# A change to a kernel

A Trainium2 kernel in Tile for eight cores. Each change is traced through the code before it is run; then its result is given, and at the end why.

## The inputs

From the reference program:

~~~python
kernel_name = 'mk_cond_resid_d4_seqx_r4_cc8392'
~~~

The reference program's inputs, by name, type and shape, before any split over the cores:

~~~text
x: bfloat16 [2, 1024, 256]
cond_8: bfloat16 [2, 8]
L0_cond_W_base: bfloat16 [256, 256]
L0_cond_b_base: bfloat16 [256]
L0_cond_As: bfloat16 [8, 16, 256]
L0_cond_Bs: bfloat16 [8, 256, 16]
L1_cond_weight: bfloat16 [8, 256, 256]
L1_cond_mask: bfloat16 [256, 256]
L1_cond_bias: bfloat16 [256]
L2_cond_skill_gate: bfloat16 [8, 256, 1024]
L2_cond_skill_up: bfloat16 [8, 256, 1024]
L2_cond_skill_down: bfloat16 [8, 1024, 256]
L2_cond_shared_gate: bfloat16 [256, 1024]
L2_cond_shared_up: bfloat16 [256, 1024]
L2_cond_shared_down: bfloat16 [1024, 256]
L3_cond_W_up: bfloat16 [8, 512, 256]
L3_cond_b_up: bfloat16 [8, 512]
L3_cond_W_gate: bfloat16 [8, 512, 256]
L3_cond_b_gate: bfloat16 [8, 512]
L3_cond_W_down: bfloat16 [8, 256, 512]
L3_cond_b_down: bfloat16 [8, 256]
~~~

## The kernel

This version passes the check below.

~~~python
import concourse.bass as bass
import concourse.tile as tile
from concourse import mybir
from concourse.libnrt import (
    PhysicalAddress,
    get_dma_mask_from_physical,
    logical_to_physical_core_id,
)
BF = mybir.dt.bfloat16
F32 = mybir.dt.float32
U32 = mybir.dt.uint32
ACT = mybir.ActivationFunctionType
OP = mybir.AluOpType
ET = mybir.EngineType
def input_shard_spec():
    return {
        "x": ("core_a", ("core_b", "hbm"), None),
        "cond_8": ("core_a", None),
        "L1_cond_weight": (None, ("core_b", "hbm"), None),
        "L1_cond_mask": (("core_b", "hbm"), None),
    }
CHUNKS = ((0, 128), (128, 64), (192, 64))
def kernel(tc, ins, outs):
    nc = tc.nc
    out = outs[0]
    with (
        tc.sbuf_pool(name="sb", bufs=1) as sb,
        tc.sbuf_pool(name="wk", bufs=3) as wk,
        tc.psum_pool(name="ps", bufs=7) as ps,
        tc.psum_pool(name="pacc", bufs=1) as pacc,
        tc.manual_schedule(engines={ET.PE, ET.Activation, ET.DVE, ET.SP, ET.Pool}),
    ):
        def T(shape, dt, name):
            return sb.tile(shape, dt, name=name)
        def P(name, dt=F32):
            n = 512 if dt == F32 else 1024
            return ps.tile([128, n], dt, name=name, tag="ps")
        mm = lambda o, l, r, start, stop: nc.tensor.matmul(o, lhsT=l, rhs=r, start=start, stop=stop, skip_group_check=True)
        lw = T([128, 4, 256], BF, "lw")
        nc.sync.dma_start(lw[:], ins["L1_cond_weight"].rearrange("(gp g2) o t -> (g2 o) gp t", g2=2))
        condb = T([128, 8], BF, "condb")
        nc.sync.dma_start(condb[:], ins["cond_8"][0, :].partition_broadcast(128))
        ident = T([128, 128], BF, "ident")
        nc.gpsimd.memset(ident[:], 1.0)
        mk = T([64, 256], BF, "mk")
        nc.gpsimd.dma_start(mk[:], ins["L1_cond_mask"][:, :])
        nc.gpsimd.affine_select(
            out=ident[:], in_=ident[:], pattern=[[-1, 128]], compare_op=OP.is_equal, fill=0.0, base=0, channel_multiplier=1
        )
        xs = T([128, 2, 256], BF, "xs")
        nc.gpsimd.dma_start(xs[:], ins["x"][0].rearrange("(t p) c -> p t c", p=128))
        bs = T([128, 2, 8, 16], BF, "bs")
        for k in range(2):
            nc.sync.dma_start(bs[:, k], ins["L0_cond_Bs"][:, k * 128 : (k + 1) * 128, :].rearrange("e p r -> p e r"))
        As = T([128, 256], BF, "As")
        nc.sync.dma_start(As[:], ins["L0_cond_As"].rearrange("e r c -> (e r) c"))
        wb = T([128, 2, 256], BF, "wb")
        nc.sync.dma_start(wb[:], ins["L0_cond_W_base"].rearrange("(k p) c -> p k c", p=128))
        ones = T([128, 512], BF, "ones")
        nc.vector.memset(ones[:], 1.0)
        def bias_row(nm, n, eng):
            t = T([128, n], BF, nm)
            eng.memset(t[:], 0.0)
            return t
        b0 = bias_row("b0", 256, nc.vector)
        nc.sync.dma_start(b0[0:1, :], ins["L0_cond_b_base"][:].unsqueeze(0))
        b1 = bias_row("b1", 256, nc.vector)
        nc.sync.dma_start(b1[0:1, :], ins["L1_cond_bias"][:].unsqueeze(0))
        eblk = T([128, 8], BF, "eblk")
        nc.gpsimd.memset(eblk[:], 2.0)
        for cm, b, st in ((1, 0, -16), (-1, 15, 16)):
            nc.gpsimd.affine_select(
                out=eblk[:], in_=eblk[:], pattern=[[st, 8]], compare_op=OP.is_ge, fill=0.0, base=b, channel_multiplier=cm
            )
        def spin(n, cols=512):
            d = P("spin")
            for _ in range(n):
                mm(d[:, 0:cols], ones[:, 0:128], ones[:, 0:cols], True, True)
        warm = T([1, 1], F32, "warm")
        nc.scalar.activation(warm[:], ones[0:1, 0:1], ACT.Gelu_apprx_tanh)
        istk = T([128, 64], BF, "istk")
        nc.vector.tensor_tensor(istk[:], ident[:, 0:64], ident[:, 64:128], OP.add)
        cstk = T([128, 4], BF, "cstk")
        for h in range(2):
            nc.vector.tensor_copy(
                cstk[h * 64 : (h + 1) * 64, :], condb[h * 64 : (h + 1) * 64, :].rearrange("p (g h) -> p h g", h=2)[:, h, :]
            )
        diag = T([128, 4, 64], BF, "diag")
        nc.vector.tensor_tensor(
            diag[:],
            istk[:].unsqueeze(1).broadcast_to([128, 4, 64]),
            cstk[:].unsqueeze(2).broadcast_to([128, 4, 64]),
            OP.mult,
        )
        spin(5)
        pm = P("pm", BF)
        for t in range(2):
            nc.tensor.transpose(pm[:, t * 64 : (t + 1) * 64], mk[:, t * 128 : (t + 1) * 128], ident[0:64, 0:64])
        mkT = T([128, 128], BF, "mkT")
        nc.scalar.copy(mkT[:], pm[:, 0:128])
        spin(1, 384)
        pwb = P("pwb")
        for gp in range(4):
            for t in range(2):
                mm(pwb[:, t * 64 : (t + 1) * 64], lw[:, gp, t * 128 : (t + 1) * 128], diag[:, gp, :], gp == 0 and t == 0, gp == 3)
        mine = T([128, 64, 2], BF, "mine")
        wq = T([128, 256, 2], BF, "wq")
        mx = T([128, 8], BF, "mx")
        idx = T([128, 8], U32, "idx")
        dlt = T([128, 1], F32, "dlt")
        th = T([128, 1], F32, "th")
        e8 = T([128, 8], F32, "e8")
        condr = T([128, 1], F32, "condr")
        Asx = T([128, 256], BF, "Asx")
        bsT = T([128, 256], BF, "bsT")
        nc.vector.max(mx[:], condb[:])
        nc.vector.max_index(idx[:], mx[:], condb[:])
        nc.vector.tensor_tensor(dlt[:], mx[:, 0:1], mx[:, 1:2], OP.subtract)
        nc.vector.tensor_tensor(e8[:], condb[:], eblk[:], OP.mult)
        nc.vector.tensor_reduce(condr[:], e8[:], axis=mybir.AxisListType.X, op=OP.add)
        nc.vector.tensor_scalar(Asx[:], As[:], condr[:, 0:1], None, OP.mult)
        nc.vector.tensor_tensor(
            mine[:].rearrange("p o t -> p t o"),
            pwb[:, 0:128].rearrange("p (t o) -> p t o", t=2),
            mkT[:].rearrange("p (t o) -> p t o", t=2),
            OP.mult,
        )
        nc.scalar.activation(th[:], dlt[:], ACT.Tanh, scale=0.5)
        def chip(arm):
            return arm.logical % 128 - arm.logical % 8, arm.logical % 8, arm.node_id_4 & 1
        def target(arm, base, rank, node):
            pd = logical_to_physical_core_id(base + rank, node, trn_type="TRN2")
            pa = PhysicalAddress.from_phys(pd)
            return dict(pid=pa.pnc, routing_id=pa.rid, dma_engine_mask=get_dma_mask_from_physical(arm.pa.phys, pd))
        with tc.collective(replica_groups=[list(range(8))], shared_outs=[wq[:]], sems=1, alternate_barrier_sems=True) as cx:
            for arm in tc.SwitchCoreId([ET.Pool], n=256):
                base, r, node = chip(arm)
                for d in range(1, 4):
                    cx.remote_dma(wq[:, (r % 4) * 64 : (r % 4 + 1) * 64, :], mine[:], remote_sem=cx.sems[0], **target(arm, base, (r & 4) + ((r + d) & 3), node))
                nc.gpsimd.tensor_copy(wq[:, (r % 4) * 64 : (r % 4 + 1) * 64, :], mine[:])
                cx.wait_inc(cx.sems[0], 48, acquire=[wq[:]])
        gw, uw, dw = [], [], []
        for e in range(3):
            gw.append(T([128, 2, 1024], BF, f"gw{e}"))
            uw.append(T([128, 2, 1024], BF, f"uw{e}"))
            dw.append(T([128, 8, 256], BF, f"dw{e}"))
        def load_gu(w_t, src, c0, c1):
            nc.sync.dma_start(w_t[:, :, c0:c1], src.rearrange("(k p) i -> p k i", p=128)[:, :, c0:c1])
        def load_d(e, d_s, k0, k1):
            nc.sync.dma_start(dw[e][:, k0:k1], d_s.rearrange("(k p) h -> p k h", p=128)[:, k0:k1])
        def pick(c):
            return nc.sync.value_load(idx[0:1, c : c + 1], min_val=0, max_val=7)
        load_gu(gw[0], ins["L2_cond_shared_gate"], 0, 512)
        r0 = pick(0)
        load_gu(uw[0], ins["L2_cond_shared_up"], 0, 512)
        load_d(0, ins["L2_cond_shared_down"], 0, 4)
        load_gu(gw[0], ins["L2_cond_shared_gate"], 512, 1024)
        load_gu(uw[0], ins["L2_cond_shared_up"], 512, 1024)
        load_d(0, ins["L2_cond_shared_down"], 4, 8)
        r1 = pick(1)
        for e, r in ((1, r0), (2, r1)):
            load_gu(gw[e], ins["L2_cond_skill_gate"][bass.ds(r, 1), :, :].rearrange("o h i -> (o h) i"), 0, 1024)
            load_gu(uw[e], ins["L2_cond_skill_up"][bass.ds(r, 1), :, :].rearrange("o h i -> (o h) i"), 0, 1024)
            load_d(e, ins["L2_cond_skill_down"][bass.ds(r, 1), :, :].rearrange("o i h -> (o i) h"), 0, 8)
        wuT = T([128, 2, 512], BF, "wuT")
        wgT = T([128, 2, 512], BF, "wgT")
        wdT = T([128, 4, 256], BF, "wdT")
        nc.sync.dma_start_transpose(wuT[:], ins["L3_cond_W_up"][bass.ds(r0, 1), :, :].rearrange("o h d -> (o h) d"))
        nc.sync.dma_start_transpose(wgT[:], ins["L3_cond_W_gate"][bass.ds(r0, 1), :, :].rearrange("o h d -> (o h) d"))
        nc.sync.dma_start_transpose(wdT[:], ins["L3_cond_W_down"][bass.ds(r0, 1), :, :].rearrange("o d h -> (o d) h"))
        bias = {}
        bcol = {}
        for nm, src, n in (("bu", "L3_cond_b_up", 512), ("bg", "L3_cond_b_gate", 512), ("bd", "L3_cond_b_down", 256)):
            bias[nm] = bias_row(nm, n, nc.gpsimd)
            nc.sync.dma_start(bias[nm][0:1, :], ins[src][bass.ds(r0, 1), :])
            bcol[nm] = T([128, n // 128], BF, nm + "c")
            nc.sync.dma_start(
                bcol[nm][:], ins[src][bass.ds(r0, 1), :].rearrange("o (c p) -> p (o c)", p=128), allow_slow_non_contiguous=True
            )
        buh = T([128, 4], F32, "buh")
        pb = P("pb", BF)
        for k in range(2):
            nc.tensor.transpose(pb[:, k * 128 : (k + 1) * 128], bs[:, k].rearrange("p e r -> p (e r)"), ident[:])
        nc.vector.tensor_copy(bsT[:], pb[:, 0:256])
        xT = T([128, 2, 256], BF, "xT")
        pt = P("pt", BF)
        for c in range(2):
            for t in range(2):
                nc.tensor.transpose(pt[:, c * 256 + t * 128 : c * 256 + (t + 1) * 128], xs[:, t, c * 128 : (c + 1) * 128], ident[:])
        nc.scalar.copy(xT[:].rearrange("p c t -> p (c t)"), pt[:, 0:512])
        wgt = T([128, 2], F32, "wgt")
        nc.vector.tensor_scalar(wgt[:, 0:1], th[:], 0.5, 0.5, OP.mult, OP.add)
        nc.vector.tensor_scalar(wgt[:, 1:2], th[:], -0.5, 0.5, OP.mult, OP.add)
        weT = T([128, 2, 256], BF, "weT")
        for c in range(2):
            pw = P("pw")
            for k in range(2):
                mm(pw[:, k * 128 : (k + 1) * 128], wb[:, k, c * 128 : (c + 1) * 128], ident[:], k == 0, False)
            mm(pw[:, 0:256], Asx[:, c * 128 : (c + 1) * 128], bsT[:], False, True)
            nc.vector.tensor_copy(weT[:, c, 0:128], pw[:, 0:128])
            nc.scalar.copy(weT[:, c, 128:256], pw[:, 128:256])
        def resid(dst, w_t, src, bias):
            pp = [[P("px") for _ in range(2)] for _ in range(2)]
            for h in range(2):
                for oc in range(2):
                    mm(pp[h][oc][:, 0:128], bias[:, oc * 128 : (oc + 1) * 128], ones[:, 0:128], True, False)
            for h in range(2):
                tk = slice(h * 128, (h + 1) * 128)
                for oc in range(2):
                    p = pp[h][oc][:, 0:128]
                    mm(p, ident[:], src[:, oc, tk], False, False)
                    for c in range(2):
                        mm(p, w_t(c, oc), src[:, c, tk], False, c == 1)
                    (nc.scalar.copy if oc else nc.vector.tensor_copy)(dst[:, oc, tk], p)
        x1 = T([128, 2, 256], BF, "x1")
        resid(x1, lambda c, oc: weT[:, c, oc * 128 : (oc + 1) * 128], xT, b0)
        x2 = T([128, 2, 256], BF, "x2")
        resid(x2, lambda t, oc: wq[:, oc * 128 : (oc + 1) * 128, t], x1, b1)
        acc = pacc.tile([128, 2, 256], F32, name="acc")
        seen = []
        def gate_up(e, c0, n, ibs):
            return gu_act(e, c0, n, ibs, *gu_mm(e, c0, n, ibs))
        def gu_mm(e, c0, n, ibs):
            pg = P("pg")
            pu = P("pu")
            for w_t, p_t in ((gw[e], pg), (uw[e], pu)):
                for j, ib in enumerate(ibs):
                    for hc in range(2):
                        mm(
                            p_t[:, j * n : (j + 1) * n],
                            w_t[:, hc, ib * 128 : (ib + 1) * 128],
                            x2[:, hc, c0 : c0 + n],
                            j == 0 and hc == 0,
                            hc == 1,
                        )
            return pg, pu
        def gu_halves(e, c0, n, ibs):
            pg = P("pg")
            pu = P("pu")
            m = n // 2
            for h in range(2):
                for w_t, p_t in ((gw[e], pg), (uw[e], pu)):
                    for j, ib in enumerate(ibs):
                        for hc in range(2):
                            mm(
                                p_t[:, j * n + h * m : j * n + (h + 1) * m],
                                w_t[:, hc, ib * 128 : (ib + 1) * 128],
                                x2[:, hc, c0 + h * m : c0 + (h + 1) * m],
                                h == 0 and j == 0 and hc == 0,
                                hc == 1,
                            )
            return pg, pu
        def gu_act(e, c0, n, ibs, pg, pu):
            m = n * len(ibs)
            gl = wk.tile([128, 512], BF, name="gl")
            nc.scalar.activation(gl[:, 0:m], pg[:, 0:m], ACT.Gelu_apprx_tanh)
            hid = wk.tile([128, 512], BF, name="hid")
            if e == 0:
                nc.vector.tensor_tensor(hid[:, 0:m], pu[:, 0:m], gl[:, 0:m], OP.mult)
            else:
                nc.vector.scalar_tensor_tensor(hid[:, 0:m], pu[:, 0:m], wgt[:, e - 1 : e], gl[:, 0:m], OP.mult, OP.mult)
            return hid
        def down(e, c0, n, ibs, hid):
            for j, ib in enumerate(ibs):
                for dc in range(2):
                    mm(
                        acc[:, dc, c0 : c0 + n],
                        dw[e][:, ib, dc * 128 : (dc + 1) * 128],
                        hid[:, j * n : (j + 1) * n],
                        not seen,
                        e == 2 and ib == 7,
                    )
                    seen.append(1)
        x3 = T([128, 2, 256], BF, "x3")
        res = [T([n, 256], BF, f"res{i}") for i, (_, n) in enumerate(CHUNKS)]
        def resid3(c0, n):
            nc.vector.tensor_tensor(x3[:, :, c0 : c0 + n], acc[:, :, c0 : c0 + n], x2[:, :, c0 : c0 + n], OP.add)
        us, tt, q, h3 = {}, {}, {}, {}
        for i, (_, n) in enumerate(CHUNKS):
            us[i] = T([128, 4, n], F32, f"us{i}")
            tt[i] = T([128, 4, n], BF, f"tt{i}")
            q[i] = T([128, 4, n], BF, f"q{i}")
            h3[i] = T([128, 4, n], BF, f"h3{i}")
        def proj0(i, w_t):
            c0, n = CHUNKS[i]
            p = P("p3")
            for hb in range(4):
                for dc in range(2):
                    mm(
                        p[:, hb * n : (hb + 1) * n],
                        w_t[:, dc, hb * 128 : (hb + 1) * 128],
                        x3[:, dc, c0 : c0 + n],
                        hb == 0 and dc == 0,
                        dc == 1,
                    )
            return p[:, 0 : 4 * n].rearrange("p (h n) -> p h n", h=4)
        def use_up(i, p):
            for hb in range(4):
                nc.scalar.activation(us[i][:, hb], p[:, hb], ACT.Identity, bias=buh[:, hb : hb + 1], scale=0.5)
            nc.scalar.activation(tt[i][:], us[i][:], ACT.Tanh)
        def use_gate(i, p):
            for hb in range(4):
                nc.vector.scalar_tensor_tensor(q[i][:, hb], p[:, hb], bcol["bg"][:, hb : hb + 1], us[i][:, hb], OP.add, OP.mult)
        def swish(i, hs):
            for sl in hs:
                nc.vector.scalar_tensor_tensor(h3[i][:, sl], tt[i][:, sl], 1.0, q[i][:, sl], OP.add, OP.mult)
        NC = CHUNKS[2][1]
        def bias2():
            pp = []
            for row in ("bu", "bg"):
                p = P("p3")
                for hb in range(4):
                    mm(p[:, hb * NC : (hb + 1) * NC], bias[row][:, hb * 128 : (hb + 1) * 128], ones[:, 0:NC], hb == 0, False)
                pp.append(p)
            return pp
        def proj2(i, pp):
            c0 = CHUNKS[i][0]
            for w_t, p in zip((wuT, wgT), pp):
                for hb in range(4):
                    for dc in range(2):
                        mm(
                            p[:, hb * NC : (hb + 1) * NC],
                            w_t[:, dc, hb * 128 : (hb + 1) * 128],
                            x3[:, dc, c0 : c0 + NC],
                            False,
                            dc == 1,
                        )
        def us_tt(i, pp, hs):
            pu = pp[0][:, 0 : 4 * NC].rearrange("p (h n) -> p h n", h=4)
            for sl in hs:
                nc.scalar.mul(us[i][:, sl], pu[:, sl], 0.5)
            for sl in hs:
                nc.scalar.activation(tt[i][:, sl], pu[:, sl], ACT.Tanh, scale=0.5)
        def q_(i, pp, hs):
            pg = pp[1][:, 0 : 4 * NC].rearrange("p (h n) -> p h n", h=4)
            for sl in hs:
                nc.vector.tensor_tensor(q[i][:, sl], pg[:, sl], us[i][:, sl], OP.mult)
        def final_pre(i, split):
            c0, n = CHUNKS[i]
            pos = [P("po") for _ in range(split)]
            w = 256 // split
            for k, po in enumerate(pos):
                mm(po[0:n, 0:w], ones[:, 0:n], bias["bd"][:, k * w : (k + 1) * w], True, False)
                for m in range(w // 128):
                    dc = k * (w // 128) + m
                    src = x3[:, dc, c0 : c0 + n]
                    mm(po[0:n, m * 128 : (m + 1) * 128], src, ident[:], False, False)
            return pos
        def final(i, pos):
            c0, n = CHUNKS[i]
            w = 256 // len(pos)
            order = [(hb, k) for hb in range(2) for k in range(len(pos))] + [(hb, k) for k in range(len(pos)) for hb in (2, 3)]
            for hb, k in order:
                h = h3[i][:, hb, :]
                mm(pos[k][0:n, 0:w], h, wdT[:, hb, k * w : (k + 1) * w], False, hb == 3)
            for k, po in enumerate(pos):
                ev = nc.vector.tensor_copy if i == 2 and k == 0 else nc.scalar.copy
                ev(res[i][:, k * w : (k + 1) * w], po[0:n, 0:w])
        A, B, C = CHUNKS
        steps = [(0, 0, 256, (2 * k, 2 * k + 1)) for k in range(4)]
        lo, hi, al = range(4), range(4, 8), range(8)
        steps += [(1, *A, lo), (1, *A, hi), (1, *B, al), (2, *A, lo), (2, *A, hi), (2, *B, al)]
        pend = []
        for k, s in enumerate(steps):
            hid = gu_act(*s, *(gu_mm if k else gu_halves)(*s))
            pend.append((*s, hid))
            while len(pend) > (2 if k < 3 else 1):
                down(*pend.pop(0))
        last = pend.pop()
        resid3(*A)
        nc.vector.tensor_scalar(buh[:], bcol["bu"][:], 0.5, None, OP.mult)
        s1, s2 = (1, *C, al), (2, *C, al)
        h1 = gate_up(*s1)
        use_up(0, proj0(0, wuT))
        pg0 = proj0(0, wgT)
        down(*last)
        use_gate(0, pg0)
        resid3(*B)
        swish(0, (slice(0, 2), slice(2, 4)))
        h2 = gate_up(*s2)
        use_up(1, proj0(1, wuT))
        use_gate(1, proj0(1, wgT))
        swish(1, (slice(0, 4),))
        down(*s1, h1)
        final(0, final_pre(0, 1))
        down(*s2, h2)
        resid3(*C)
        ppc = bias2()
        proj2(2, ppc)
        halves = (slice(0, 2), slice(2, 4))
        us_tt(2, ppc, halves)
        q_(2, ppc, halves)
        swish(2, halves)
        final(1, final_pre(1, 1))
        final(2, final_pre(2, 2))
        gat = [T([n, 8, 256], BF, f"gat{i}") for i, (_, n) in enumerate(CHUNKS)]
        out_v = out.rearrange("b (s q) d -> q (b s) d", q=256)
        with tc.collective(
            replica_groups=[list(range(8))], shared_outs=[g[:] for g in gat], sems=3, alternate_barrier_sems=True
        ) as cc:
            for arm in tc.SwitchCoreId([ET.Pool, ET.SP], n=256):
                base, r, node = chip(arm)
                if r:
                    for i in range(3):
                        cc.remote_dma(gat[i][:, r, :], res[i][:], remote_sem=cc.sems[i], **target(arm, base, 0, node))
                else:
                    cc.wait_entry_barrier(synchronizes=[g[:] for g in gat])
                    for i, (c0, n) in enumerate(CHUNKS):
                        nc.gpsimd.tensor_copy(gat[i][:, 0, :], res[i][:])
                        cc.wait_inc(cc.sems[i], 3 * 16 + 4 * 8, acquire=[gat[i][:]])
                        nc.sync.dma_start(out_v[c0 : c0 + n], gat[i][:])
~~~

## The check

Each version is built for the chip and then run in the instruction-level simulator with its race detector on. The run must end, and the outputs must be finite and agree with the reference within bounds. A version can fail by a data race, a semaphore race, a deadlock, NaN or inf, wrong values, a read of memory that it has not written, or a refusal by the build. The simulator fills memory that was never written with NaN and refuses most reads of bytes that still belong to an earlier tile. Tile gives a tile its slot at its first write; tiles of one tag take their slots in the order in which the code first writes them, while other ready work may be reordered; a deadlock over slots is found when the kernel is built.

## Change 1, to the kernel above

~~~diff
--- before.py
+++ after.py
@@ -19,7 +19,7 @@
         "L1_cond_weight": (None, ("core_b", "hbm"), None),
         "L1_cond_mask": (("core_b", "hbm"), None),
     }
-CHUNKS = ((0, 128), (128, 64), (192, 64))
+CHUNKS = ((0, 128), (128, 96), (224, 32))
 def kernel(tc, ins, outs):
     nc = tc.nc
     out = outs[0]
@@ -177,7 +177,7 @@
             nc.sync.dma_start(
                 bcol[nm][:], ins[src][bass.ds(r0, 1), :].rearrange("o (c p) -> p (o c)", p=128), allow_slow_non_contiguous=True
             )
-        buh = T([128, 4], F32, "buh")
+        buc = T([128, 4], F32, "buc")
         pb = P("pb", BF)
         for k in range(2):
             nc.tensor.transpose(pb[:, k * 128 : (k + 1) * 128], bs[:, k].rearrange("p e r -> p (e r)"), ident[:])
@@ -271,7 +271,8 @@
                         e == 2 and ib == 7,
                     )
                     seen.append(1)
-        x3 = T([128, 2, 256], BF, "x3")
+        x3 = T([128, 2, 352], BF, "x3")
+        nc.gpsimd.memset(x3[:, :, 256:352], 0.0)
         res = [T([n, 256], BF, f"res{i}") for i, (_, n) in enumerate(CHUNKS)]
         def resid3(c0, n):
             nc.vector.tensor_tensor(x3[:, :, c0 : c0 + n], acc[:, :, c0 : c0 + n], x2[:, :, c0 : c0 + n], OP.add)
@@ -279,8 +280,10 @@
         for i, (_, n) in enumerate(CHUNKS):
             us[i] = T([128, 4, n], F32, f"us{i}")
             tt[i] = T([128, 4, n], BF, f"tt{i}")
-            q[i] = T([128, 4, n], BF, f"q{i}")
-            h3[i] = T([128, 4, n], BF, f"h3{i}")
+            q[i] = T([128, 4, n], F32 if i == 2 else BF, f"q{i}")
+            h3[i] = T([128, 4, 128 if i == 2 else n], BF, f"h3{i}")
+        nc.gpsimd.memset(h3[2][:, :, CHUNKS[2][1] :], 0.0)
+        nc.gpsimd.tensor_scalar(wdT[:], wdT[:], 0.5, None, OP.mult)
         def proj0(i, w_t):
             c0, n = CHUNKS[i]
             p = P("p3")
@@ -296,10 +299,10 @@
             return p[:, 0 : 4 * n].rearrange("p (h n) -> p h n", h=4)
         def use_up(i, p):
             for hb in range(4):
-                nc.scalar.activation(us[i][:, hb], p[:, hb], ACT.Identity, bias=buh[:, hb : hb + 1], scale=0.5)
-            nc.scalar.activation(tt[i][:], us[i][:], ACT.Tanh)
-        def use_gate(i, p):
-            for hb in range(4):
+                nc.scalar.activation(us[i][:, hb], p[:, hb], ACT.Identity, bias=buc[:, hb : hb + 1])
+            nc.scalar.activation(tt[i][:], us[i][:], ACT.Tanh, scale=0.5)
+        def use_gate(i, p, hbs=range(4)):
+            for hb in hbs:
                 nc.vector.scalar_tensor_tensor(q[i][:, hb], p[:, hb], bcol["bg"][:, hb : hb + 1], us[i][:, hb], OP.add, OP.mult)
         def swish(i, hs):
             for sl in hs:
@@ -325,41 +328,37 @@
                             False,
                             dc == 1,
                         )
-        def us_tt(i, pp, hs):
-            pu = pp[0][:, 0 : 4 * NC].rearrange("p (h n) -> p h n", h=4)
+        def act2(pp, hs):
+            pu, pg = (p[:, 0 : 4 * NC].rearrange("p (h n) -> p h n", h=4) for p in pp)
+            nc.scalar.activation(tt[2][:], pu, ACT.Tanh, scale=0.5)
+            nc.vector.scalar_tensor_tensor(q[2][:], tt[2][:], 1.0, pu, OP.add, OP.mult)
             for sl in hs:
-                nc.scalar.mul(us[i][:, sl], pu[:, sl], 0.5)
-            for sl in hs:
-                nc.scalar.activation(tt[i][:, sl], pu[:, sl], ACT.Tanh, scale=0.5)
-        def q_(i, pp, hs):
-            pg = pp[1][:, 0 : 4 * NC].rearrange("p (h n) -> p h n", h=4)
-            for sl in hs:
-                nc.vector.tensor_tensor(q[i][:, sl], pg[:, sl], us[i][:, sl], OP.mult)
+                nc.vector.tensor_tensor(h3[2][:, sl, 0:NC], pg[:, sl], q[2][:, sl], OP.mult)
         def final_pre(i, split):
             c0, n = CHUNKS[i]
+            m_ = 128 if i == 2 else n
             pos = [P("po") for _ in range(split)]
             w = 256 // split
             for k, po in enumerate(pos):
-                mm(po[0:n, 0:w], ones[:, 0:n], bias["bd"][:, k * w : (k + 1) * w], True, False)
+                mm(po[0:m_, 0:w], ones[:, 0:m_], bias["bd"][:, k * w : (k + 1) * w], True, False)
                 for m in range(w // 128):
                     dc = k * (w // 128) + m
-                    src = x3[:, dc, c0 : c0 + n]
-                    mm(po[0:n, m * 128 : (m + 1) * 128], src, ident[:], False, False)
+                    mm(po[0:m_, m * 128 : (m + 1) * 128], x3[:, dc, c0 : c0 + m_], ident[:], False, False)
             return pos
         def final(i, pos):
             c0, n = CHUNKS[i]
+            m_ = 128 if i == 2 else n
             w = 256 // len(pos)
             order = [(hb, k) for hb in range(2) for k in range(len(pos))] + [(hb, k) for k in range(len(pos)) for hb in (2, 3)]
             for hb, k in order:
-                h = h3[i][:, hb, :]
-                mm(pos[k][0:n, 0:w], h, wdT[:, hb, k * w : (k + 1) * w], False, hb == 3)
+                mm(pos[k][0:m_, 0:w], h3[i][:, hb, :], wdT[:, hb, k * w : (k + 1) * w], False, hb == 3)
             for k, po in enumerate(pos):
                 ev = nc.vector.tensor_copy if i == 2 and k == 0 else nc.scalar.copy
                 ev(res[i][:, k * w : (k + 1) * w], po[0:n, 0:w])
         A, B, C = CHUNKS
         steps = [(0, 0, 256, (2 * k, 2 * k + 1)) for k in range(4)]
         lo, hi, al = range(4), range(4, 8), range(8)
-        steps += [(1, *A, lo), (1, *A, hi), (1, *B, al), (2, *A, lo), (2, *A, hi), (2, *B, al)]
+        steps += [(1, *A, lo), (1, *A, hi), (1, *B, lo), (1, *B, hi), (2, *A, lo), (2, *A, hi), (2, *B, lo)]
         pend = []
         for k, s in enumerate(steps):
             hid = gu_act(*s, *(gu_mm if k else gu_halves)(*s))
@@ -368,33 +367,38 @@
                 down(*pend.pop(0))
         last = pend.pop()
         resid3(*A)
-        nc.vector.tensor_scalar(buh[:], bcol["bu"][:], 0.5, None, OP.mult)
-        s1, s2 = (1, *C, al), (2, *C, al)
-        h1 = gate_up(*s1)
+        nc.vector.tensor_copy(buc[:], bcol["bu"][:])
+        sb2, s1, s2 = (2, *B, hi), (1, *C, al), (2, *C, al)
+        hb2 = gate_up(*sb2)
+        down(*last)
         use_up(0, proj0(0, wuT))
         pg0 = proj0(0, wgT)
-        down(*last)
-        use_gate(0, pg0)
+        down(*sb2, hb2)
+        use_gate(0, pg0, (0, 1))
         resid3(*B)
+        use_gate(0, pg0, (2, 3))
         swish(0, (slice(0, 2), slice(2, 4)))
+        h1 = gate_up(*s1)
+        pu1 = proj0(1, wuT)
+        pg1 = proj0(1, wgT)
+        use_up(1, pu1)
+        use_gate(1, pg1)
         h2 = gate_up(*s2)
-        use_up(1, proj0(1, wuT))
-        use_gate(1, proj0(1, wgT))
         swish(1, (slice(0, 4),))
+        final(0, final_pre(0, 1))
         down(*s1, h1)
-        final(0, final_pre(0, 1))
+        po1 = final_pre(1, 1)
         down(*s2, h2)
         resid3(*C)
+        final(1, po1)
         ppc = bias2()
         proj2(2, ppc)
-        halves = (slice(0, 2), slice(2, 4))
-        us_tt(2, ppc, halves)
-        q_(2, ppc, halves)
-        swish(2, halves)
-        final(1, final_pre(1, 1))
+        act2(ppc, (slice(0, 2), slice(2, 4)))
         final(2, final_pre(2, 2))
-        gat = [T([n, 8, 256], BF, f"gat{i}") for i, (_, n) in enumerate(CHUNKS)]
+        gat = [T([n, 8, 256], BF, f"gat{i}") for i, (_, n) in enumerate(CHUNKS[:2])] + [T([128, 2, 256], BF, "gat2")]
         out_v = out.rearrange("b (s q) d -> q (b s) d", q=256)
+        def slot(i, r):
+            return gat[i][:, r, :] if i < 2 else gat[2][r // 2 * 32 : r // 2 * 32 + 32, r % 2, :]
         with tc.collective(
             replica_groups=[list(range(8))], shared_outs=[g[:] for g in gat], sems=3, alternate_barrier_sems=True
         ) as cc:
@@ -402,10 +406,17 @@
                 base, r, node = chip(arm)
                 if r:
                     for i in range(3):
-                        cc.remote_dma(gat[i][:, r, :], res[i][:], remote_sem=cc.sems[i], **target(arm, base, 0, node))
+                        cc.remote_dma(slot(i, r), res[i][:], remote_sem=cc.sems[i], **target(arm, base, 0, node))
                 else:
                     cc.wait_entry_barrier(synchronizes=[g[:] for g in gat])
                     for i, (c0, n) in enumerate(CHUNKS):
-                        nc.gpsimd.tensor_copy(gat[i][:, 0, :], res[i][:])
+                        nc.gpsimd.tensor_copy(slot(i, 0), res[i][:])
                         cc.wait_inc(cc.sems[i], 3 * 16 + 4 * 8, acquire=[gat[i][:]])
-                        nc.sync.dma_start(out_v[c0 : c0 + n], gat[i][:])
+                        if i < 2:
+                            nc.sync.dma_start(out_v[c0 : c0 + n], gat[i][:])
+                        else:
+                            nc.sync.dma_start(
+                                out.rearrange("b (s q) d -> (b s) q d", q=256)
+                                .rearrange("(a h) q d -> a q h d", h=2)[:, c0 : c0 + n],
+                                gat[2][:],
+                            )
~~~

### Trace

1. Diff, in order.
 - CHUNKS becomes (0,128), (128,96), (224,32).
 - `buh` becomes `buc`.
 - `x3` widens to 352 columns, and Pool zeroes 256:352.
 - `q[2]` turns F32. `h3[2]` becomes [128,4,128], and Pool zeroes columns 32:.
 - Pool halves `wdT` in place.
 - `use_up` drops the 0.5, and tanh gains it. `use_gate` takes `hbs`.
 - `us_tt`, `q_` and the chunk 2 `swish` are replaced by `act2`.
 - `final_pre` and `final` use 128 rows for chunk 2.
 - `steps` splits B into lo and hi. The tail is reordered, with `sb2` taken out of the loop.
 - `gat2` becomes [128,2,256], addressed through `slot`. The last output DMA is rewritten.

2. Bank sizes. B with 4 blocks fills 4*96 = 384 fp32 columns, and `gl` and `hid` hold 512. C with 8 blocks fills 8*32 = 256. `proj0(1)` fills 384 columns, and chunk 2 fills 4*32 = 128. All stay within one 512-column bank. The former `al` for B would have needed 768, which the split into lo and hi avoids.

3. Does any block of B or C go missing? Expert 0 covers all 256 columns. For B, `(1,*B,lo)`, `(1,*B,hi)`, `(2,*B,lo)` and `sb2 = (2,*B,hi)` all reach `down`. For C, `s1` and `s2` do. There are 11 steps. At k=10 the list holds (2,A,hi) and (2,B,lo), and it pops A,hi, so A is complete before `resid3(*A)`. `down(*last)` and `down(*sb2, hb2)` both stand before `resid3(*B)`, and `down(*s2, h2)` stands before `resid3(*C)`. Each sum is complete when it is read.

4. `acc` bits. `not seen` gives the start flag to the very first matmul only. By the Trainium skill's PSUM page a start clears the whole bank's bits and later matmuls overwrite or add per column, so one start suffices for every column. DVE reads of A and PE writes of B share that bank. Tile serialises a same-bank pair of engines, so no collision follows.

5. Arithmetic of the halving. Chunks 0 and 1: `us` = u + bu, `tt` = tanh(us/2), `q` = (g + bg)*us, and `h3` = (tt+1)*q, which is 2*silu(u)*gate. Halved `wdT` restores the scale. Chunk 2: `q[2]` = (tt+1)*pu and `h3` = pg*q, again twice, with both biases already in PSUM through `bias2`. The `bd` row and the x3 identity product never pass through `wdT`. A multiplication by 0.5 loses nothing in ordinary bf16 values. Values agree.

6. Who writes `buc`? `nc.vector.tensor_copy(buc[:], bcol["bu"][:])` stands before the first `use_up`, and no `buh` remains. `us[2]` is now neither written nor read.

7. Do the padded operands read NaN? `final_pre(2, 2)` reads x3 columns 224:352: 224:256 come from `resid3(*C)`, 256:352 from the memset. `h3[2]` columns 0:32 come from `act2` in two slices covering all four blocks, and 32:128 from the memset. The surplus output rows 32..127 hold only the bias, and `po[0:n, 0:w]` reads 32 rows. Closed.

8. Pool order and legality. The new Pool work touches SBUF only, which matters because GpSimd cannot access PSUM. `wdT` comes from an SP transpose issued before the bias rows' DMAs. Pool waits for that DMA, then halves, and PE reads `wdT` in `final` through tracked dependencies. Could Pool and SP wait on each other? SP's bias rows need Pool memsets that precede the halving in Pool's program, and the transpose needs `r0` and no Pool work from the halving on. No cycle. For DVE, each `act2` instruction has one PSUM input (pu, then pg), within the one-PSUM-input rule.

9. Slots. `ps` has 7.
 - `gate_up(sb2)` takes two, then `proj0` two. `pg0` is freed after `use_gate(0, pg0, (2, 3))`, whose inputs PE has already issued.
 - `h1` takes two, `pu1` and `pg1` two, `h2` two, and `final_pre(0, 1)` one. All earlier ones are freed by ACT or DVE work depending on earlier PE work.
 - `po1`, `ppc` (2) and the last two `po` make five.
 - `hid` has three slots: at most `last` and `hb2`, later `h1` and `h2`, are live after the loop, and early in the loop `down` pops before the fourth is needed. No stall lasts.

10. Cross-engine order in the tail. PE runs `proj0(1, wuT)` after `resid3(*B)`. That DVE read waits for `down(*sb2, hb2)`, which PE issued earlier. DVE's `hid` for `h1` follows `swish(0)`, and PE's `gate_up(*s1)` needs only x2. `final(0)` needs `swish(0)`, and `final(1, po1)` needs `swish(1)`; both come earlier in DVE's program. No cycle.

11. `slot`. For r=0: partitions 0:32, half 0. For r=3: 32:64, half 1. For r=7: 96:128, half 1. The eight slots tile [128,2] exactly once, so the final read finds every byte. Each rank sends one DMA per semaphore as before, so the seven senders are unchanged. The count 3*16+4*8 = 80 is not upset by the new heights. `acquire=[gat[i][:]]` orders the DMA behind the wait.

12. Last output DMA. The destination view is [4,32,2,256]: a steps two ranks, q one row, h one rank, d is contiguous. Element order is a, q, h, d. Source order is partition (32a+q), h, d. Counts are 4*32*2*256 = 65536 and 128*2*256 = 65536. Rank 2a+h matches `r // 2` and `r % 2`, so the values land correctly.

13. Will the builder take it? The two shapes differ, [4,32,2,256] against [128,2,256], and q and h cannot merge, so the DRAM side keeps four dims. No plain DMA in the earlier code has four dims; `bs` is loaded in two halves of three. The skill's DMA page warns about an SBUF pattern whose later dim steps partitions. Here the written SBUF view keeps all 128 partitions in dim 0, so the printed operand does not do that. Whether the builder splits or refuses is not printed. This stays an open risk.

14. Space. `gat2` shrinks from 4 KiB to 1 KiB per partition, while x3 grows by 384 bytes and `h3[2]` by 512. `us` and `tt` keep the same sum over chunks, so there is no pressure.

15. Forecast. Values, slots, banks and semaphore counts all close. The riskiest new access is the final four-dim store of `gat[2]`: its data order is closed by `slot` and by the wait on `cc.sems[2]`. A build refusal there is the only plausible failure, and a pass is the likelier result.

Verdict before the run: it passes the check (chance of passing: 68 in 100).

### Result

The version deadlocked.

~~~text
concourse.bass_interp.DeadlockException: Deadlock detected!
Tile buc_1532 (needed by I-1913, InstTensorCopy from kernel.py::370) is waiting for a slot of tag 'buc' (without tag= or offset=, a tile's tag is its name) of pool 'sb' (bufs=1); all of that tag's slots are held by buc_1520.
If the tiles on a line above must be live at the same time, raise bufs= for their tag or give some of them another tag.
Core 0, ins I-1935, InstTensorScalarPtr from kernel.py::261 deadlocked waiting for instruction I-1913, InstTensorCopy from kernel.py::370 to start in instruction I-1935
Core 0, ins I-1953, InstActivation from kernel.py::302 deadlocked waiting for instruction I-1913, InstTensorCopy from kernel.py::370 to complete in instruction I-1953
Core 0, ins I-1954, InstActivation from kernel.py::302 deadlocked waiting for instruction I-1913, InstTensorCopy from kernel.py::370 to complete in instruction I-1954
Core 0, ins I-1954, InstActivation from kernel.py::302 deadlocked waiting for instruction I-1953, InstActivation from kernel.py::302 to start in instruction I-1954
Core 0, ins I-1955, InstActivation from kernel.py::302 deadlocked waiting for instruction I-1954, InstActivation from kernel.py::302 to start in instruction I-1955
Core 0, ins I-1956, InstActivation from kernel.py::302 de
~~~

## Trying a fix

The message says that tile `buc_1532`, first written by I-1913, waits for a slot of tag `buc` in pool `sb` (bufs=1), held by `buc_1520`. Two tiles carry that name: the loop builds `bcol["bu"]` as `nm + "c"`, and the change renames `buh` to `T([128, 4], F32, "buc")`. The loop's tile is written first by its DMA. Its last reader is `nc.vector.tensor_copy(buc[:], bcol["bu"][:])`, which is also the first write of the new tile. The copy needs a slot that only its own completion can free. I-1935 and the activations I-1953 to I-1955 wait behind it, directly or in a chain; the text is cut at I-1956. Both tiles must be live in the copy, so the new one needs its own name. The loop's other column names, `bgc` and `bdc`, are used once each, and no other printed name repeats in `sb`.

~~~diff
--- before.py
+++ after.py
@@ -178,5 +178,5 @@
                 bcol[nm][:], ins[src][bass.ds(r0, 1), :].rearrange("o (c p) -> p (o c)", p=128), allow_slow_non_contiguous=True
             )
-        buc = T([128, 4], F32, "buc")
+        buc = T([128, 4], F32, "buh")
         pb = P("pb", BF)
         for k in range(2):
~~~

With the name `buh` the F32 tile has a tag of its own, so the copy finds a free slot while `bcol["bu"]` keeps its own. The cost is 16 bytes of data per partition plus padding, which the smaller `gat2` outweighs. The main risk was hidden by the deadlock: the last store pairs a [4, 32, 2, 256] destination with a [128, 2, 256] source, and the build may refuse the unequal shapes. A pass is still the likelier result. Chance of passing: 73 in 100.

The patched version was refused by the build.

~~~text
ValueError: Unable to balance aps with more than 3 dims for APs out and gat2_2185 with shapes [4, 32, 2, 256] and [128, 2, 1, 256]; aps [[131072, 4], [256, 32], [65536, 2], [1, 256]] and [[512, 128], [256, 2], [1, 1], [1, 256]]
Generated at kernel.py:418
ant_traceback:   File "test.py", line 546, in test_kernel
_ret = kernel(tc, ins, outs)
File "kernel.py", line 418, in kernel
nc.sync.dma_start(
I-2210:  SP DMACopy wait:S[Pool_88]>=15 wait:S[DMAHW7_88]>=48 wait:S[collective_3_88]>=80 out=[sym_ap(out)] in=[sym_ap(gat2_2185)] queue=qSPDynamicHW mode=Copy oob_is_err=True cce_op=AluOpType.bypass single_packet=False ant_dge_precooked=False  update:S[DMAHW7_88]+=16 layer=timed_kernel
~~~

### A second try, on top of the first

The first fault is gone: nothing waits for tag `buc`, and a refusal that it hid now shows. The message names the DMA at kernel.py:418, I-2210, the last store of `gat[2]`. Its destination `out` has shape [4, 32, 2, 256] with steps 131072, 256, 65536 and 1. No two neighbouring dims merge: 32 rows of step 256 span 8192, not 131072, and 2 ranks of step 65536 do not make one row step. The source `gat2_2185` is [128, 2, 1, 256], its 128 partitions in one dim, and the builder balances at most 3 dims. This is the open risk of step 13. The repair must store with at most three dims. Partitions 32a to 32a+31 hold ranks 2a and 2a+1, so four stores of [32, 2, 256] through `out_v` match on both sides, in the form that chunks 0 and 1 use.

~~~diff
--- before.py
+++ after.py
@@ -416,7 +416,4 @@
                             nc.sync.dma_start(out_v[c0 : c0 + n], gat[i][:])
                         else:
-                            nc.sync.dma_start(
-                                out.rearrange("b (s q) d -> (b s) q d", q=256)
-                                .rearrange("(a h) q d -> a q h d", h=2)[:, c0 : c0 + n],
-                                gat[2][:],
-                            )
+                            for a in range(4):
+                                nc.sync.dma_start(out_v[c0 : c0 + n, 2 * a : 2 * a + 2, :], gat[2][a * 32 : (a + 1) * 32])
~~~

Each store pairs [32, 2, 256] with [32, 2, 256], so no dim has to be split. Four stores of 16384 elements cover all 65536, and ranks 2a and 2a+1 match `slot`. Each reads part of `gat[2]` after the declared count of 80, so the acquire still covers it. The added risks are three more DMAs in the SP arm and a fault in values or ordering that the refused build has not yet let the simulator reach; the trace closes those, so a pass is likely. Chance of passing: 86 in 100.

The patched version passed the check.

The run confirms both mends; the patched version was not run on a chip. The two patches together cure the two faults and add no order. The run of the first try shows that the rename alone ends the deadlock, and the run of the second that four stores of three dims are accepted with right values. It gives up the single store of chunk 2 for four of 32 partitions each. The rest of the change stands, and no other printed place needs mending.

## Why change 1 failed

The deadlock turns on one rule, which the message itself states: without `tag=` or `offset=`, a tile's tag is its name, and `sb` is opened with `bufs=1`. Before the change the name "buh" protected these lines, since the loop's `nm + "c"` never yields it.

The refusal turns on a second rule, printed in the builder's message: it cannot balance access patterns of more than 3 dims. Equal element counts and a right order are not enough. The old store of chunk 2 paired `out_v[c0 : c0 + n]` with a `gat[2]` of the same shape, in three dims. Packing two ranks beside each other in each of four partition groups put the row between the two parts of the rank on the DRAM side, which left four dims.

On a chip. The build stops while the instructions are being ordered, so no program exists and nothing reaches a chip.

The trace in hindsight. Step 6 went wrong. It asked who writes `buc`, found the copy standing before the first `use_up`, and noted that no `buh` remained. It treated `buc` as a new name and never compared it with the names that the code computes.

Step 9 counted slots for `ps` and `hid` only, so the tags of `sb` were never checked. Step 14 left out growth in chunk 1: `h3[1]` and `q[1]` each go from 512 to 768 bytes, which does not bear on the result.

Step 13 saw the four-dim store as an open risk, and the second run turned it into a refusal. Step 12 had the data order of that store right, but order does not settle whether the builder accepts it. The forecast of step 15 was wrong twice: slots did not close, and a refusal was not the only plausible failure. The pass came only with the patched version, in which both places are mended.

To carry over. When a change renames or adds a tile in a one-buffer pool whose tags come from names, evaluate every name built from strings in that pool and look for an equal one, above all where the new tile is written from the tile of the same name. When a change repacks a buffer, count the dims of each DMA that stores it after merging, and split the DMA where more than three remain.
